# A change to a kernel

A Trainium2 kernel in raw Bass. Each change is traced through the code before it is run; then its result is given, and at the end why.

## The inputs

From the reference program:

~~~python
kernel_name = 'mk_audio_tower_d1_tok_audfeat512_r4_9bf9b0'
~~~

The reference program's inputs, by name, type and shape:

~~~text
x: float32 [32, 256, 64]
L0_tok_kernel: float32 [9, 64, 128]
L0_tok_bias: float32 [128]
L0_attn_in_proj_w: float32 [128, 644]
L0_attn_conv_w: float32 [384, 1, 4]
L0_attn_conv_b: float32 [384]
L0_attn_dt_bias: float32 [4]
L0_attn_A_log: float32 [4]
L0_attn_D_skip: float32 [4]
L0_attn_norm_w: float32 [256]
L0_attn_out_proj_w: float32 [256, 128]
L0_ffn_ln_in_g: float32 [128]
L0_ffn_ln_in_b: float32 [128]
L0_ffn_router_w: float32 [128, 16]
L0_ffn_router_b: float32 [16]
L0_ffn_ew1: float32 [16, 128, 512]
L0_ffn_eb1: float32 [16, 512]
L0_ffn_ew2: float32 [16, 512, 128]
L0_ffn_eb2: float32 [16, 128]
L0_ffn_sw1: float32 [128, 256]
L0_ffn_sb1: float32 [256]
L0_ffn_sw2: float32 [256, 128]
L0_ffn_sb2: float32 [128]
L0_ffn_ff_ln_g: float32 [128]
L0_ffn_ff_ln_b: float32 [128]
L0_ffn_ff_w1: float32 [128, 512]
L0_ffn_ff_b1: float32 [512]
L0_ffn_ff_w2: float32 [512, 128]
L0_ffn_ff_b2: float32 [128]
~~~

## The kernel

This version passes the check below. Parts that the changes do not touch are left out, as marked.

~~~python
import concourse.bass as bass
from concourse import mybir
from collections import namedtuple
from contextlib import ExitStack
Unit = namedtuple("Unit", "u n q")
def skewed(eng, body, units, turns=2):
    def unit(i, c):
        return Unit(turns * i + c, i + c // turns, c % turns)
    body(unit(0, 0), None, None)
    body(unit(0, 1), unit(0, 0), None)
    for c in range(turns):
        body(unit(0, c + 2), unit(0, c + 1), unit(0, c))
# ... lines 13 to 30 left out
def ahead(eng, front, back, units, lead, turns=2):
    def unit(i, c):
        return Unit(turns * i + c, i + c // turns, c % turns)
    def both(i, c):
# ... lines 35 to 48 left out
def later(eng, counter, value):
    if not isinstance(value, int) or value > 0:
        eng.wait_ge(counter, value)
def audio_tower(nc, x2, tok_kernel, tok_bias, in_proj, conv_w, conv_b, dt_bias, A_log, D_skip, norm_w,
# ... lines 53 to 56 left out
    i32 = mybir.dt.int32
# ... lines 58 to 60 left out
    ds = bass.ds
    SEQS, LIN, CIN, TAPS = 32, 256, 64, 9
    L = LIN - TAPS + 1
    F = 128
    CH = L // 2
    UNITS = SEQS // 2
    NCH = 2 * SEQS
    UT = 2 * L
    NH, HD, NS = 4, 64, 64
    DI = NH * HD
    KC = 4
    PADL = KC - 1
    E, DH, DSH = 16, 512, 256
    NF = DH // 128
    TEMP = 0.7
    EPS = 1e-5
    TOK_EPS = 1e-7
    LAM = 1.0 / (1.0 + TOK_EPS)
    T = SEQS * L
    BLK = 128
    NBLK = (2 * T) // BLK + E - 1
    CAP = (T // BLK + 1) * BLK
    SPARE = E + 1
    SLOTS = E * CAP + SPARE * BLK
# ... lines 85 to 88 left out
    GROUPS = [range(u, u + 2) for u in range(0, UNITS - 2, 2)] + [range(u, u + 1) for u in (UNITS - 2, UNITS - 1)]
    ROUTE_AT = [g[-1] + 4 for g in GROUPS[:-1]]
    EW = DH + NF + F
    x_slots = nc.dram_tensor("x_slots", (SLOTS, F + 1), fp32, kind="Internal").ap()
    y_tokens = nc.dram_tensor("y_tokens", (CH * 2 * NCH, F), fp32, kind="Internal").ap()
    ctx = ExitStack()
    with ctx:
        def sb(name, shape, dt=fp32):
            return ctx.enter_context(nc.sbuf_tensor(name, shape, dt))
# ... lines 98 to 123 left out
        b_s2 = sb("b_s2", [CH, F])
# ... lines 125 to 146 left out
        TABLE = sb("TABLE", [1, 6 * 128], i32)
        TAIL = sb("TAIL", [1, E], i32)
        st3 = sb("st3", [CH, 4, 6])
        mv3 = sb("mv3", [CH, 4, 2])
        ve3 = sb("ve3", [CH, 4])
        rs3 = sb("rs3", [CH, 4])
# ... lines 153 to 165 stand in the diff
        def take(parts, *shape):
            n = 1
# ... lines 168 to 171 left out
            assert pos[0] <= ARENA, pos[0]
# ... lines 173 to 224 left out
        ms = take(CH, 4)
# ... lines 226 to 269 left out
        slot_f = take(CH, 16)
# ... lines 271 to 308 left out
        psum = ctx.enter_context(nc.psum_tensor("psum", [128, 8, 512], fp32))
# ... lines 310 to 336 left out
        with nc.Block() as block:
# ... lines 338 to 356 left out
            def _(pool):
                nc.gpsimd.memset(zero_src[:, 0:F], 0.0)
                nc.gpsimd.memset(zero_src[:, F:F + 1].bitcast(i32), NO_ROW).then_inc(zeros_ready, 1)
                nc.gpsimd.memset(minus_half[:, :], -0.5)
# ... lines 361 to 367 stand in the diff
                nc.gpsimd.memset(ident[:, :], 0.0)
# ... lines 369 to 372 left out
                link(pool, pool_step, nc.gpsimd.iota(iota_r, pattern=[[CAP, E]], base=0, channel_multiplier=0))
# ... lines 374 to 407 left out
            def _(act):
# ... lines 409 to 418 left out
                for full, (hi, lo) in splits:
                    nc.scalar.activation(hi, full, ACT.Copy).then_inc(hi_ready, 1)
# ... lines 421 to 471 left out
        names = ("x_in0 x_in1 xT_psum hn_hi_ready xT_ready x_hi_ready convT_psum cT_ready conv_done tanh_done biased h_ready "
                 "stats_ready rstd_ready hn_ready hnT_psum hnT_ready pd_ready dtu_ready ip_ready ip_used "
                 "bc_psum bc_begun bc_used bct_ready nab_ready exp_ready dt_ready dec_ready px_ready xd_ready g_ready pb_ready scan_done "
                 "m_ready y_psum t_ready yg_ready sq_ready sq_summed po_ready pr_ready ms_ready rr_ready "
                 "po_used dve_link pool_link "
                 "spare_filled st_zeroed ve8_ready rs8_ready xst_ready hhT_psum hhT_ready lg_psum "
                 "lg_ready up_psum up_used ffn_scaled down_psum moe_ready staged mask_ready ranks_psum "
                 "slots_ready idx_ready seen_ready total_psum tail_ready entry_ready entry_psum "
                 "diff_ready gate_ready wload tails_filled")
        s = {n: sem("a_" + n) for n in names.split()}
        S = namedtuple("S", s)(**s)
# ... lines 483 to 489 stand in the diff
            return ROUTE_AT.index(t) if t in ROUTE_AT else None
        def chosen(t):
# ... lines 492 to 497 stand in the diff
            return slice(4 * F * u, 4 * F * (u + 1))
        with nc.Block() as block:
            x2t = x2.rearrange("(n p) c -> p n c", p=128)
            @block.sync
            def _(sp):
# ... lines 503 to 507 left out
                for dst, src in ((lng[:, :], ln_g), (lnb[:, :], ln_b), (rw[:, :], router_w),
                                 (rb[:, :], rows(router_b, CH)), (w_s1[:, :], sw1), (b_s1[:, :], sb1),
                                 (w_s2[:, :, :], sw2.rearrange("(c p) f -> p c f", p=128)),
                                 (b_s2[:, :], rows(sb2, CH)), (fg[:, :], ffg),
# ... lines 512 to 517 left out
                for n in range(SPARE):
                    sp.dma_start(x_slots[E * CAP + n * BLK:E * CAP + (n + 1) * BLK, :], zero_src[:, :])\
                        .then_inc(S.spare_filled, 16)
                for u in range(2, UNITS):
# ... lines 522 to 527 left out
                sp.wait_ge(S.ip_ready, 4 * UNITS)
                sp.wait_ge(S.pd_ready, UNITS)
# ... lines 530 to 532 left out
                sp.wait_ge(S.yg_ready, 2 * UNITS - 2)
                first_layers(LATE, E)
# ... lines 535 to 541 stand in the diff
                sp.wait_ge(S.spare_filled, 16 * SPARE)
                sp.wait_ge(S.wload, 16 * 5)
            @block.tensor
            def _(pe):
# ... lines 546 to 579 left out
                def dt_projection(b, t):
                    pe.wait_ge(S.hnT_ready, b + 1)
                    pe.wait_ge(S.tanh_done, b + 1)
                    later(pe, S.moe_ready, t - 3)
                    for j in range(4):
                        t0 = PADL + CH * (j % 2)
                        last = product(psum[0:CH, 1, 128 * j:128 * j + 128],
                                       [v[:, j // 2, t0:t0 + CH] for v in hnT2[b % 2]],
                                       [v[:, 516:644] for v in w_in2], True, True)
                    last.then_inc(S.pd_ready, 1)
                def bc_projection(b):
                    later(pe, S.ip_used, 4 * b)
                    product(psum[:, 3, 0:UT], [v[:, 512:640] for v in w_in2],
                            [v[:, :, PADL:] for v in hnT2[b % 2]], True, True).then_inc(S.bc_psum, 1)
                def projection(b, k, d):
# ... lines 595 to 599 left out
                    if k == 1:
                        pe.wait_ge(S.ip_used, 4 * b + 1)
                    if k == 2:
                        pe.wait_ge(S.bc_used, b + 1)
                    if k == 3:
                        pe.wait_ge(S.ip_used, 4 * b + 3)
                        if d is not None:
                            pe.wait_ge(S.up_used, 2 * d + 2)
# ... lines 608 to 611 left out
                    else:
                        for w in range(KC):
                            last = product(o, [v[:, w, part * 128:(part + 1) * 128] for v in w_tap2],
                                           [v[:, :, w:w + L] for v in hnT2[b % 2]], w == 0, w == KC - 1)
                    last.then_inc(S.ip_ready, 1)
                def x_rows(b):
                    pe.wait_ge(S.ip_used, 4 * b + 2)
                    later(pe, S.scan_done, 2 * b)
                    for j in range(4):
                        for k in range(2):
                            col = j * DI + k * 128
                            last = nc.tensor.transpose(psum[0:CH, 5 + col // 512,
                                                            col % 512:col % 512 + 128],
                                                       XT[b % 2][:, k, j * CH:(j + 1) * CH], ident[:, :])
# ... lines 626 to 632 stand in the diff
                    pe.wait_ge(S.bct_ready, c + 1)
                    t0 = n * L
                    nc.tensor.matmul(psum[0:CH, 4, 0:L], BT[c % 2][:, t0:t0 + CH], CT[c % 2][:, t0:t0 + L],
                                     start=True, stop=True)
                    nc.tensor.matmul(psum[0:CH, 4, L:L + CH], BT[c % 2][:, t0 + CH:t0 + L],
                                     CT[c % 2][:, t0 + CH:t0 + L], start=True, stop=True)\
                        .then_inc(S.g_ready, 1)
                def decays(c, n):
# ... lines 641 to 646 left out
                    for h in range(NH):
                        for k in range(2):
                            col = (h % 2) * L + k * CH
                            last = nc.tensor.transpose(psum[0:CH, 5 + h // 2, col:col + CH],
                                                       dec[c % 2][:, 2 * n + k, h:h + 1].to_broadcast([CH, CH]),
                                                       ident[0:CH, 0:CH])
                    last.then_inc(S.pb_ready, 1)
# ... lines 654 to 666 stand in the diff
                                                M1[:, h, :], start=False, stop=True)
# ... lines 668 to 673 stand in the diff
                                                    Yg[:, k, j * CH:(j + 1) * CH], w_out[:, k, :],
                                                    start=(k == 0), stop=(k == 1))
# ... lines 676 to 684 stand in the diff
                def hh_transposes(d, a, t):
                    pe.wait_ge(S.xst_ready, d + 1)
                    if a is not None:
                        pe.wait_ge(S.xT_ready, a + 1)
                    else:
                        pe.wait_ge(S.hnT_ready, UNITS)
# ... lines 691 to 696 left out
                def logits(d):
                    if d == 0:
                        pe.wait_ge(ld_ffn, 16 * 15)
                    pe.wait_ge(S.hhT_ready, d + 1)
                    for j in range(4):
                        last = nc.tensor.matmul(psum[0:CH, 0, j * E:(j + 1) * E],
                                                hhT[:, j * CH:(j + 1) * CH], rw[:, :], start=True, stop=True)
                    last.then_inc(S.lg_psum, 1)
                def shared_up(d, b):
                    if b is not None:
# ... lines 707 to 712 stand in the diff
                def shared_down(d, a, b):
                    if d == 0:
                        pe.wait_ge(S.ffn_scaled, 1)
                    pe.wait_ge(S.up_used, 2 * d + 2)
                    if a is not None:
                        pe.wait_ge(S.tanh_done, a + 1)
                    elif b is not None:
# ... lines 720 to 725 stand in the diff
                                                    SH[:, k, j * CH:(j + 1) * CH], w_s2[:, k, :],
                                                    start=(k == 0), stop=(k == 1))
                    last.then_inc(S.down_psum, 1)
                def ranks(m, d):
# ... lines 730 to 733 left out
                    later(pe, S.lg_ready, GROUPS[m][-1] + 1)
                    if m == len(GROUPS) - 1:
                        pe.wait_ge(S.slots_ready, m)
                    n = 4 * len(GROUPS[m])
# ... lines 738 to 741 left out
                                         start=False, stop=False)
# ... lines 743 to 749 stand in the diff
                    if b is not None: dt_projection(b, t); bc_projection(b)
                    if a is not None: x_transposes(a)
                    if b is not None: projection(b, 0, d)
                    if a is not None: conv(a, b)
                    if d is not None: hh_transposes(d, a, t)
                    if c is not None: mix(c, 0)
                    if a is not None: conv_rows(a)
                    if c is not None: scores(c, 1); decays(c, 1)
                    if m is not None: ranks(m, d)
# ... lines 759 to 778 stand in the diff
                last.then_inc(S.entry_psum, 1)
            @block.scalar
            def _(act):
                def x_copy(a):
                    act.wait_ge(S.xT_psum, a + 1)
                    later(act, S.convT_psum, a)
                    nc.scalar.activation(xT2[0][:, :, :], psum[:, 0, :].rearrange("p (b t) -> p b t", b=2),
                                         ACT.Copy).then_inc(S.x_hi_ready, 1)
                def convT_copy(a):
                    act.wait_ge(S.convT_psum, a + 1)
                    later(act, S.conv_done, a)
                    nc.scalar.activation(cT, psum[:, 1, 0:UT], ACT.Copy).then_inc(S.cT_ready, 1)
# ... lines 791 to 797 left out
                def relu(a):
                    act.wait_ge(S.biased, a + 1)
                    nc.scalar.activation(Hb[:, rows_of(a)], v_b, ACT.Relu).then_inc(S.h_ready, 1)
# ... lines 801 to 807 left out
                def normed(d):
                    act.wait_ge(S.rs8_ready, d + 1)
                    if d >= NXS:
                        act.wait_ge(scattered[d % NXS], 128 * (d // NXS))
                    for j in range(4):
                        last = nc.scalar.activation(x_st[d % NXS][0:CH, j, 0, 0:F],
                                                    Hb[:, 4 * F * d + j * F:4 * F * d + (j + 1) * F],
                                                    ACT.Identity, scale=rs8[:, 4 + j:5 + j], bias=nm2[:, j:j + 1])
                    last.then_inc(S.xst_ready, 1)
                def hnT_copy(a):
                    act.wait_ge(S.hnT_psum, a + 1)
                    later(act, S.ip_ready, 4 * (a - 1))
                    nc.scalar.activation(hnT2[a % 2][0][:, :, PADL:],
                                         psum[:, 0, 0:UT].rearrange("p (b t) -> p b t", b=2),
                                         ACT.Copy).then_inc(S.hn_hi_ready, 1)
                def silu(b, k):
# ... lines 824 to 828 left out
                    if what == "z":
                        nc.scalar.activation(Z[b % 2][:, part, :], i, ACT.Silu).then_inc(S.ip_used, 1)
                    else:
                        nc.scalar.activation(XT[b % 2][:, part, :], i, ACT.Silu, bias=cb[:, part:part + 1])\
                            .then_inc(S.ip_used, 1)
                def bc_begin(b):
                    act.wait_ge(S.bc_psum, b + 1)
                    later(act, S.bct_ready, b)
                    nc.scalar.activation(bc_sum.rearrange("p b t -> p (b t)"), psum[:, 3, 0:UT], ACT.Identity,
                                         scale=cw_bc[:, KC - 1:KC], bias=cb[:, 2:3]).then_inc(S.bc_begun, 1)
                def bc_silu(b):
                    act.wait_ge(S.bc_used, b + 1)
                    i = bc_sum.rearrange("p b t -> p (b t)")
                    nc.scalar.activation(BT[b % 2], i[0:64, :], ACT.Silu)
                    nc.scalar.activation(CT[b % 2], i[64:128, :], ACT.Silu).then_inc(S.bct_ready, 1)
                def square(c, n):
                    act.wait_ge(S.yg_ready, 2 * c + n + 1)
                    if n == 0:
                        later(act, S.pr_ready, c)
                    nc.scalar.activation(Sq[:, :, n * L:(n + 1) * L], Yg[:, :, n * L:(n + 1) * L],
                                         ACT.Square).then_inc(S.sq_ready, 1)
                def hhT_copy(d):
                    if d == 0:
                        act.wait_ge(ld_ffn, 16 * 15)
                    act.wait_ge(S.hhT_psum, d + 1)
                    nc.scalar.activation(hhT, psum[:, 0, 0:UT], ACT.Identity, scale=lng[:, 0:1],
                                         bias=lnb[:, 0:1]).then_inc(S.hhT_ready, 1)
                def stage(d):
                    act.wait_ge(S.xst_ready, d + 1)
                    if d < NXS:
                        act.wait_ge(S.st_zeroed, d + 1)
                    nc.scalar.activation(x_st[d % NXS][0:CH, :, :, F].bitcast(i32).rearrange("p j k -> p (j k)"),
                                         row_ids[:, 8 * d:8 * d + 8], ACT.Copy)
                    nc.scalar.activation(x_st[d % NXS][0:CH, :, 1, 0:F], x_st[d % NXS][0:CH, :, 0, 0:F],
                                         ACT.Copy).then_inc(S.staged, 1)
                def shared_silu(d):
                    later(act, S.down_psum, d)
                    for k in range(2):
# ... lines 867 to 882 stand in the diff
                    if d is not None: normed(d)
                    if b is not None: silu(b, 0)
                    if d is not None: stage(d)
                    if b is not None: bc_silu(b)
                    if a is not None: convT_copy(a)
                    if d is not None: hhT_copy(d)
                    if a is not None: tanh(a); relu(a)
                    if b is not None: silu(b, 1)
                    if c is not None: square(c, 0)
                    if b is not None: silu(b, 2)
                    if d is not None: shared_silu(d)
# ... lines 894 to 902 stand in the diff
            @block.gpsimd
            def _(pool):
                last_slot = pool.to_reg(SLOTS - 1)
                def add_bias(a):
                    pool.wait_ge(S.tanh_done, a + 1)
                    later(pool, S.h_ready, a)
                    nc.gpsimd.tensor_tensor(v_b.rearrange("p (j f) -> p j f", f=F),
                                            v_t.rearrange("p (j f) -> p j f", f=F),
                                            tokb[:, :].unsqueeze(1).broadcast_to([CH, 4, F]),
                                            ALU.add).then_inc(S.biased, 1)
                def exp_of(b):
                    pool.wait_ge(S.nab_ready, b + 1)
                    nc.gpsimd.tensor_tensor(ee, euler[0:CH, :], nab, ALU.pow).then_inc(S.exp_ready, 1)
# ... lines 916 to 922 left out
                def decay_of(b):
                    pool.wait_ge(S.dt_ready, b + 1)
                    later(pool, S.pb_ready, 2 * (b - 1))
                    link(pool, S.pool_link, nc.gpsimd.tensor_tensor(
                        dA, dt[b % 2], a_neg[:, :, :].rearrange("p j h -> p (j h)"), ALU.mult))
                    link(pool, S.pool_link, nc.gpsimd.tensor_tensor(ee2, euler[0:CH, :], dA, ALU.pow))
                    nc.gpsimd.tensor_tensor(dec[b % 2].rearrange("p j h -> p (j h)"), ee2, keep[:, :],
                                            ALU.mult).then_inc(S.dec_ready, 1)
                def gate(c, n):
                    pool.wait_ge(S.t_ready, 2 * c + n + 1)
                    if n == 0:
                        pool.wait_ge(S.ip_used, 4 * c + 4)
                        later(pool, S.po_ready, c)
                        later(pool, S.sq_ready, 2 * c)
                    nc.gpsimd.tensor_tensor(Yg[:, :, n * L:(n + 1) * L], Tg[:, :, n * L:(n + 1) * L],
                                            Z[c % 2][:, :, n * L:(n + 1) * L], ALU.mult)\
                        .then_inc(S.yg_ready, 1)
                def rr_of(c):
                    pool.wait_ge(S.ms_ready, c + 1)
                    nc.gpsimd.tensor_tensor(rr, ms, minus_half[0:CH, 0:4], ALU.pow).then_inc(S.rr_ready, 1)
                def rs8_of(c):
# ... lines 944 to 953 left out
                def scatter(u, js):
                    g = group_of(u)
                    if js[0] == 0:
                        pool.wait_ge(S.idx_ready, g + 1)
# ... lines 958 to 960 left out
                    for j in js:
                        for k in range(2):
# ... lines 963 to 972 stand in the diff
                    if v is not None and v < UNITS - 5: scatter(v, (2, 3))
                    if a is not None: add_bias(a)
                    if c is not None: gate(c, 0)
# ... lines 976 to 991 stand in the diff
            def _(dve):
# ... lines 993 to 1015 left out
                def dt_first(b):
# ... lines 1017 to 1026 left out
                def dt_rest(b):
# ... lines 1028 to 1039 left out
                def bc_taps(b):
                    dve.wait_ge(S.bc_begun, b + 1)
                    u = psum[:, 3, 0:UT].rearrange("p (b t) -> p b t", b=2)
                    for back in range(1, KC):
                        o = bc_sum[:, :, back:]
                        last = V.scalar_tensor_tensor(o, u[:, :, 0:L - back], cw_bc[:, KC - 1 - back:KC - back], o,
# ... lines 1046 to 1049 left out
                def x_scale(b):
                    dve.wait_ge(S.px_ready, b + 1)
                    dve.wait_ge(S.dt_ready, b + 1)
                    later(dve, S.y_psum, 2 * b)
                    V.tensor_tensor(Xd.rearrange("p j (h d) -> p (j h) d", d=HD),
                                    psum[0:CH, 5:7, :].rearrange("p k (g d) -> p (k g) d", d=HD),
                                    dt[b % 2].unsqueeze(2).broadcast_to([CH, 4 * NH, HD]),
                                    ALU.mult).then_inc(S.xd_ready, 1)
                def long_scans(c, n):
                    dve.wait_ge(S.pb_ready, 2 * c + n + 1)
                    for g in range(2):
                        V.tensor_tensor_scan(
                            L0.rearrange("p h t -> p (h t)")[:, g * 2 * L:(g + 1) * 2 * L],
                            psum[0:CH, 5 + g, 0:2 * L], diag2.rearrange("p h t -> p (h t)"),
                            0.0, ALU.mult, ALU.add)
                def short_scans(c, n):
                    for h in range(NH):
                        col = (h % 2) * L + CH
                        last = V.tensor_tensor_scan(L1[:, h, :], psum[0:CH, 5 + h // 2, col:col + CH],
                                                    ident[0:CH, 0:CH], 0.0, ALU.mult, ALU.add)
                    last.then_inc(S.scan_done, 1)
                def decayed_scores(c, n):
                    w = 2 * c + n
                    dve.wait_ge(S.scan_done, w + 1)
                    dve.wait_ge(S.g_ready, w + 1)
                    later(dve, S.y_psum, w)
                    V.tensor_tensor(M0, L0, psum[0:CH, 4, 0:L].unsqueeze(1).broadcast_to([CH, NH, L]),
                                    ALU.mult)
                    V.tensor_tensor(M1, L1, psum[0:CH, 4, L:L + CH].unsqueeze(1)
                                    .broadcast_to([CH, NH, CH]), ALU.mult).then_inc(S.m_ready, 1)
                def skip_add(c, n):
                    w = 2 * c + n
                    dve.wait_ge(S.y_psum, w + 1)
                    if n == 0:
                        later(dve, S.yg_ready, 2 * c)
# ... lines 1085 to 1091 stand in the diff
                    V.tensor_tensor(Sq[:, 0, :], Sq[:, 0, :], Sq[:, 1, :], ALU.add)\
# ... lines 1093 to 1099 stand in the diff
                    dve.wait_ge(S.po_ready, c + 1)
                    for j in range(4):
                        row = Hb[:, 4 * F * c + j * F:4 * F * c + (j + 1) * F]
                        last = V.scalar_tensor_tensor(row, psum[0:CH, 7, j * F:(j + 1) * F],
                                                      rr[:, j:j + 1], row, ALU.mult, ALU.add)
                    last.then_inc(S.po_used, 1)
                def new_stats(c):
                    dve.wait_ge(S.po_used, c + 1)
# ... lines 1108 to 1117 left out
                    V.tensor_scalar(ve8[:, 0:4], var, EPS, None, ALU.add)
                    V.tensor_scalar(ve8[:, 4:8], var, 1.0 + EPS, EPS * EPS, ALU.mult, ALU.add)\
                        .then_inc(S.ve8_ready, 1)
                def logits(d):
                    dve.wait_ge(S.lg_psum, d + 1)
                    V.tensor_tensor(LG[:, 4 * E * d:4 * E * (d + 1)].rearrange("p (j e) -> p j e", e=E),
# ... lines 1124 to 1129 stand in the diff
                    over_e = lambda v: v.unsqueeze(2).broadcast_to([CH, n, E])
                    rev = rev_iota[0:CH, :].unsqueeze(1).broadcast_to([CH, n, E])
                    lg = LG[:, g.start * E:g.stop * E].rearrange("p (g e) -> p g e", e=E)
                    first, second = oh[:, 0:n, 0, :], oh[:, 0:n, 1, :]
                    kk, ll, kx = key[:, 0:n, :], lg2[:, 0:n, :], k1[:, 0:n]
                    if "first" in parts:
                        dve.wait_ge(S.lg_ready, GROUPS[m][-1] + 1)
# ... lines 1137 to 1140 left out
                        own(V.tensor_tensor(first, rev, over_e(kx), ALU.is_equal))
                        own(V.scalar_tensor_tensor(ll, first, -3.0e38, lg, ALU.mult, ALU.add))
                    if "second" in parts:
# ... lines 1144 to 1147 left out
                        own(V.tensor_tensor(second, rev, over_e(kx), ALU.is_equal))
                        V.tensor_tensor(mask[:, 0:n * E].rearrange("p (g e) -> p g e", e=E), first, second,
                                        ALU.add).then_inc(S.mask_ready, 1)
                def slots(m):
                    n = 4 * len(GROUPS[m])
                    dve.wait_ge(S.ranks_psum, m + 1)
                    V.tensor_tensor(slot[:, 0:n, :],
                                    psum[0:CH, 0, 128:128 + n * E].rearrange("p (g e) -> p g e", e=E),
                                    region[0:CH, :].unsqueeze(1).broadcast_to([CH, n, E]), ALU.add)\
# ... lines 1157 to 1162 left out
                    for k in range(2):
                        last = V.tensor_tensor(pick[:, 0:2 * n, :].rearrange("p (g k) e -> p g k e", k=2)[:, :, k, :],
# ... lines 1165 to 1180 stand in the diff
                        V.tensor_scalar(b_s2[:, :], b_s2[:, :], 0.25, None, ALU.mult)
# ... lines 1182 to 1184 left out
                    if c is not None: long_scans(c, 0)
                    if b is not None: dt_first(b)
                    if a is not None: x_rest(a)
                    if c is not None: short_scans(c, 0); decayed_scores(c, 0)
                    if b is not None: bc_taps(b)
                    if b is not None: dt_rest(b)
                    if c is not None: skip_add(c, 0); long_scans(c, 1); short_scans(c, 1); decayed_scores(c, 1)
                    if a is not None: stats(a)
# ... lines 1193 to 1209 stand in the diff
                V.tensor_scalar(rows_over, blocks, -float(BLK), float(CAP), ALU.mult, ALU.add)
                own(V.tensor_tensor_scan(cumP, blocks, blocks, 0.0, ALU.add, ALU.max))
                own(V.tensor_tensor(le, cumP.unsqueeze(1).broadcast_to([128, 2, E]),
                                    block_no[:, :].unsqueeze(2).broadcast_to([128, 2, E]), ALU.is_le))
                own(V.tensor_tensor(led, le, rows_over.unsqueeze(1).broadcast_to([128, 2, E]), ALU.mult))
                own(V.tensor_reduce(ends, le, AX.X, ALU.add))
                own(V.tensor_reduce(moved, led, AX.X, ALU.add))
                V.scalar_tensor_tensor(entry[:, 0:2], block_no[:, :], float(BLK), moved, ALU.mult, ALU.add)
# ... lines 1218 to 1221 left out
                V.tensor_tensor(lgv, lgv, m1[:, :].unsqueeze(2).broadcast_to([CH, NCH, E]), ALU.subtract)
# ... lines 1223 to 1227 left out
                own(V.reciprocal(VAL[:, 0, :], gsum))
# ... lines 1229 to 1238 stand in the diff
                at[0] = done
# ... lines 1240 to 1245 left out
        names = "xT_psum hT_ready w1_ready up_psum eh_ready down_psum yo_ready"
# ... lines 1247 to 1249 left out
        with nc.Block() as block:
            @block.sync
            def _(sp):
                def load(t):
                    row = sp.value_load(TABLE[0:1, ds(t.u + XROW, 1)], min_val=0, max_val=SLOTS - BLK)
                    later(sp, y_stored[t.q], 16 * t.n)
                    sp.dma_start(xb[t.q], x_slots[ds(row, BLK), :]).then_inc(x_here[t.q], 16)
                streamed(sp, load, NBLK, 8)
            @block.tensor
            def _(pe):
                def body(a, b, c):
# ... lines 1261 to 1276 left out
                    if c:
# ... lines 1278 to 1284 left out
                        last.then_inc(X.down_psum, 1)
# ... lines 1286 to 1298 left out
            def _(pool):
                last_row = pool.to_reg(CH * 2 * NCH - 1)
                def scatter(t):
                    pool.wait_ge(X.yo_ready, t.u + 1)
                    pool.sem_inc(pool_turns)
                    nc.gpsimd.indirect_dma_start(
                        out=y_tokens, out_offset=bass.IndirectOffsetOnAxis(ap=xb[t.q][:, F:F + 1].bitcast(i32), axis=0),
                        in_=YO[t.q], in_offset=None, bounds_check=last_row, oob_is_err=False)\
                        .then_inc(y_stored[t.q], 16)
# ... lines 1308 to 1311 left out
            def _(dve):
                def body(t, _, c):
                    if t:
# ... lines 1315 to 1317 left out
                        nc.vector.tensor_copy(w1_blk[t.q % 4], w1[:, ds(at, EW)]).then_inc(X.w1_ready, 1)
# ... lines 1319 to 1322 left out
                    if c:
                        dve.wait_ge(X.down_psum, c.u + 1)
# ... lines 1325 to 1333 left out
        with nc.Block() as block:
            outv = out.rearrange("(g p) f -> p g f", p=CH)
            @block.sync
            def _(sp):
# ... lines 1338 to 1350 left out
                for q in range(2):
                    sp.wait_ge(stored[q], 32 * (UNITS // 2))
# ... lines 1353 to 1373 left out
            def _(dve):
                step_begin, step = stepper(dve, D.dve_own)
                def mixture(a):
# ... lines 1377 to 1397 left out
                    nc.vector.tensor_scalar(ve3[:, :], mv3[:, :, 1], EPS, None, ALU.add).then_inc(D.ve_ready, 1)
# ... lines 1399 to 1405 left out
                def final(c):
                    dve.wait_ge(D.down_psum, c.u + 1)
# ... lines 1408 to 1419 left out
            def _(pe):
                def body(a, b, c):
# ... lines 1422 to 1428 left out
                    if c:
                        pe.wait_ge(D.up_used, 4 * c.u + 4)
# ... lines 1431 to 1436 left out
                        last.then_inc(D.down_psum, 1)
# ... lines 1438 to 1444 left out
            def _(act):
                def body(a, b, c):
                    if b:
# ... lines 1448 to 1454 left out
                        for k in range(NF):
# ... lines 1456 to 1458 left out
                            nc.scalar.activation(FH[:, k, :], psum[:, 1 + k, 0:UT], ACT.Silu,
                                                 bias=b_f1[:, k:k + 1]).then_inc(D.up_used, 1)
# ... lines 1461 to 1493 left out
~~~

## The check

Each version is built for the chip and then run in the instruction-level simulator with its race detector on. The run must end, and the outputs must be finite and agree with the reference within bounds. A version can fail by a data race, a semaphore race, a deadlock, NaN or inf, wrong values, a read of memory that it has not written, or a refusal by the build. The simulator fills memory that was never written with NaN and refuses most reads of bytes that still belong to an earlier tile.

## Change 1, to the kernel above

~~~diff
--- before.py
+++ after.py
@@ -153,13 +153,13 @@
         ve8 = sb("ve8", [CH, 8])
         rs8 = sb("rs8", [CH, 8])
         zero_src = sb("zero_src", [128, F + 1])
-        idx = [sb(f"idx{q}", [128, 16], i32) for q in range(2)]
+        idx = [sb(f"idx{q}", [128, 16], i32) for q in range(3)]
         seen = sb("seen", [CH, E])
         seen16 = sb("seen16", [CH, E], bf16)
         Hb = sb("Hb", [CH, NCH * F])
         MOE = sb("MOE", [CH, UNITS * 512])
         LG = sb("LG", [CH, NCH * E])
-        ARENA = 31536
+        ARENA = 31520
         arena_at = nc.sbuf_base
         arena = sb("arena", [128, ARENA])
         pos = [0]
@@ -361,7 +361,7 @@
                 nc.gpsimd.memset(euler[:, :], EXP1)
                 nc.gpsimd.memset(eps_row[:, :], EPS)
                 nc.gpsimd.memset(ones_col[:, :], 1.0)
-                for q in range(2):
+                for q in range(3):
                     nc.gpsimd.memset(idx[q][:, :], NO_ROW)
                 nc.gpsimd.memset(ones_sq[:, :], 1.0)
                 nc.gpsimd.memset(band, 1.0)
@@ -483,7 +483,7 @@
         x_in = (S.x_in0, S.x_in1)
         scattered = [sem(f"scattered{q}") for q in range(NXS)]
         chunks = (("x", 0, 2), ("x", 1, 2), ("z", 0, 3), ("z", 1, 3))
-        STEPS = UNITS + 6
+        LAST = UNITS - 1
         def at(t, lag):
             return t - lag if 0 <= t - lag < UNITS else None
         def routed(t):
@@ -492,6 +492,8 @@
             return [m for m in range(len(GROUPS) - 1) if t == GROUPS[m][-1] + 3]
         def routed_before(t):
             return len([m for m in ROUTE_AT if m < t])
+        def sums_bank(c):
+            return 1 if c >= LAST - 1 else 4
         def group_of(u):
             return [u in g for g in GROUPS].index(True)
         def rows_of(u):
@@ -535,7 +537,7 @@
                 sp.wait_ge(S.po_used, UNITS)
                 first_layers(0, LATE)
                 sp.wait_ge(S.tail_ready, 1)
-                for e in range(E):
+                for e in range(E // 2):
                     to = sp.value_load(TAIL[0:1, e:e + 1], min_val=0, max_val=E * CAP - BLK)
                     sp.dma_start(x_slots[ds(to, BLK), :], zero_src[:, :]).then_inc(S.tails_filled, 16)
                 sp.wait_ge(S.tails_filled, 16 * E)
@@ -626,7 +628,9 @@
                     last.then_inc(S.px_ready, 1)
                 def scores(c, n):
                     w = 2 * c + n
-                    if n == 0:
+                    if n == 0 and c == LAST:
+                        pe.wait_ge(S.m_ready, w)
+                    elif n == 0:
                         later(pe, S.ms_ready, c)
                     else:
                         pe.wait_ge(S.m_ready, w)
@@ -654,13 +658,16 @@
                 def mix(c, n):
                     w = 2 * c + n
                     pe.wait_ge(S.m_ready, w + 1)
-                    if n == 0:
+                    if c == LAST:
+                        pe.wait_ge(S.up_used, 2 * c - 2)
+                        pe.wait_ge(S.ip_used, 4 * c + (2, 4)[n])
+                    elif n == 0:
                         later(pe, S.po_used, c)
                     else:
                         pe.wait_ge(S.t_ready, w)
                     for h in range(NH):
                         p, k = (h % 2) * 64, h // 2
-                        o = psum[p:p + 64, 7, k * L:(k + 1) * L]
+                        o = psum[p:p + 64, 2 + n if c == LAST else 7, k * L:(k + 1) * L]
                         nc.tensor.matmul(o, Xd[:, 2 * n, h * HD:(h + 1) * HD], M0[:, h, :],
                                          start=True, stop=False)
                         last = nc.tensor.matmul(o[:, CH:L], Xd[:, 2 * n + 1, h * HD:(h + 1) * HD],
@@ -668,6 +675,8 @@
                     last.then_inc(S.y_psum, 1)
                 def output(c):
                     pe.wait_ge(S.yg_ready, 2 * c + 2)
+                    if c == LAST:
+                        pe.wait_ge(S.po_used, c)
                     for j in range(4):
                         for k in range(2):
                             last = nc.tensor.matmul(psum[0:CH, 7, j * F:(j + 1) * F],
@@ -676,9 +685,13 @@
                     last.then_inc(S.po_ready, 1)
                 def row_sums(c):
                     pe.wait_ge(S.sq_summed, c + 1)
-                    pe.wait_ge(S.m_ready, 2 * c + 2)
-                    for j in range(4):
-                        last = nc.tensor.matmul(psum[0:CH, 4, 480 + j:481 + j],
+                    if c >= LAST - 1:
+                        pe.wait_ge(S.moe_ready, LAST - 1)
+                        later(pe, S.ms_ready, c)
+                    else:
+                        pe.wait_ge(S.m_ready, 2 * c + 2)
+                    for j in range(4):
+                        last = nc.tensor.matmul(psum[0:CH, sums_bank(c), 480 + j:481 + j],
                                                 Sq[:, 0, j * CH:(j + 1) * CH], ones_col[:, :],
                                                 start=True, stop=True)
                     last.then_inc(S.pr_ready, 1)
@@ -707,6 +720,7 @@
                         pe.wait_ge(S.ip_used, 4 * b + 3)
                     else:
                         later(pe, S.up_used, 2 * d)
+                        pe.wait_ge(S.t_ready, 2 * UNITS)
                     for k in range(2):
                         nc.tensor.matmul(psum[:, 2 + k, 0:UT], w_s1[:, k * 128:(k + 1) * 128], hhT,
                                          start=True, stop=True).then_inc(S.up_psum, 1)
@@ -720,6 +734,7 @@
                         pe.wait_ge(S.dtu_ready, b + 1)
                     else:
                         later(pe, S.moe_ready, d)
+                        pe.wait_ge(S.ms_ready, UNITS)
                     for j in range(4):
                         for k in range(2):
                             last = nc.tensor.matmul(psum[0:CH, 1, j * F:(j + 1) * F],
@@ -743,7 +758,7 @@
                     nc.tensor.matmul(o.rearrange("p (g e) -> p g e", e=E),
                                      ones_sq[:, 0:CH], seen16[:, :].unsqueeze(1).broadcast_to([CH, n, E]),
                                      start=False, stop=True).then_inc(S.ranks_psum, 1)
-                for t in range(STEPS):
+                for t in range(UNITS):
                     a, b, c, d = at(t, 0), at(t, 1), at(t, 2), at(t, 3)
                     m = routed(t)
                     if c is not None: decays(c, 0); scores(c, 0)
@@ -759,20 +774,56 @@
                     if d is not None: logits(d)
                     if b is not None: projection(b, 1, None); projection(b, 2, None); x_rows(b)
                     if d is not None: shared_up(d, b)
-                    if d == UNITS - 1: ranks(len(GROUPS) - 1, d)
                     if c is not None: mix(c, 1)
                     if b is not None: projection(b, 3, d)
                     if d is not None: shared_down(d, a, b)
                     if c is not None: output(c)
                     if a is not None: hn_transposes(a, d, t)
                     if c is not None: row_sums(c)
+                p, q, r = LAST - 2, LAST - 1, LAST
+                m = len(GROUPS) - 3
+                dt_projection(r, UNITS)
+                decays(q, 0); scores(q, 0)
+                projection(r, 0, p)
+                hh_transposes(p, None, UNITS)
+                bc_projection(r)
+                logits(p)
+                projection(r, 1, None)
+                mix(q, 0)
+                decays(q, 1); scores(q, 1)
+                ranks(m, p)
+                x_rows(r)
+                mix(q, 1)
+                decays(r, 0)
+                projection(r, 2, None)
+                shared_up(p, r)
+                scores(r, 0)
+                projection(r, 3, p)
+                shared_down(p, None, r)
+                decays(r, 1)
+                output(q)
+                mix(r, 0)
+                scores(r, 1)
+                row_sums(q)
+                mix(r, 1)
+                output(r); row_sums(r)
+                hh_transposes(q, None, UNITS + 1)
+                logits(q)
+                shared_up(q, None)
+                ranks(m + 1, q)
+                shared_down(q, None, None)
+                hh_transposes(r, None, UNITS + 2)
+                logits(r)
+                shared_up(r, None)
+                ranks(m + 2, r)
+                shared_down(r, None, None)
                 pe.wait_ge(S.seen_ready, len(GROUPS))
                 pe.wait_ge(S.lg_ready, UNITS)
-                pe.wait_ge(S.moe_ready, UNITS)
                 nc.tensor.matmul(psum[:, 0, 0:E], ones_sq[:, :], seen16[:, :], start=True, stop=True)\
                     .then_inc(S.total_psum, 1)
                 pe.wait_ge(S.entry_ready, 1)
                 pe.wait_ge(S.up_used, 2 * UNITS)
+                pe.wait_ge(S.moe_ready, UNITS)
                 for n in range(6):
                     last = nc.tensor.transpose(psum[0:1, 1 + n // 4, n % 4 * 128:(n % 4 + 1) * 128],
                                                entry[:, n:n + 1], ident[:, :])
@@ -867,16 +918,13 @@
                         act.wait_ge(S.up_psum, 2 * d + k + 1)
                         nc.scalar.activation(SH[:, k, :], psum[:, 2 + k, 0:UT], ACT.Silu,
                                              bias=b_s1[:, k:k + 1]).then_inc(S.up_used, 1)
-                def shared_out(d):
-                    act.wait_ge(S.down_psum, d + 1)
-                    nc.scalar.activation(MOE[:, rows_of(d)], psum[0:CH, 1, :], ACT.Copy).then_inc(S.moe_ready, 1)
                 def residual_input(d):
                     act.wait_ge(S.rs8_ready, d + 1)
                     for j in range(4):
                         h = Hb[:, 4 * F * d + j * F:4 * F * d + (j + 1) * F]
                         nc.scalar.activation(h, h, ACT.Identity, scale=r1p[:, 4 * d + j:4 * d + j + 1],
                                              bias=nmr[:, 4 * d + j:4 * d + j + 1])
-                for t in range(STEPS):
+                for t in range(UNITS):
                     a, b, c, d = at(t, 0), at(t, 1), at(t, 2), at(t, 3)
                     if b is not None: bc_begin(b)
                     if a is not None: x_copy(a)
@@ -894,9 +942,37 @@
                     if a is not None: norm(a)
                     if c is not None: square(c, 1)
                     if b is not None: silu(b, 3)
-                    if d is not None: shared_out(d)
                     if a is not None: hnT_copy(a)
                     if d is not None: residual_input(d)
+                p, q, r = LAST - 2, LAST - 1, LAST
+                normed(p)
+                silu(r, 0)
+                bc_begin(r)
+                hhT_copy(p)
+                stage(p)
+                silu(r, 1)
+                square(q, 0)
+                bc_silu(r)
+                square(q, 1)
+                silu(r, 2)
+                shared_silu(p)
+                silu(r, 3)
+                residual_input(p)
+                square(r, 0); square(r, 1)
+                normed(q)
+                hhT_copy(q)
+                stage(q)
+                shared_silu(q)
+                residual_input(q)
+                normed(r)
+                hhT_copy(r)
+                stage(r)
+                shared_silu(r)
+                residual_input(r)
+                act.wait_ge(S.tail_ready, 1)
+                for e in range(E // 2, E):
+                    to = act.value_load(TAIL[0:1, e:e + 1], min_val=0, max_val=E * CAP - BLK)
+                    act.dma_start(x_slots[ds(to, BLK), :], zero_src[:, :]).then_inc(S.tails_filled, 16)
                 act.wait_ge(S.diff_ready, 1)
                 nc.scalar.activation(LG[:, :], LG[:, :], ACT.Exp, scale=1.0 / TEMP)
                 nc.scalar.activation(e2, gsum, ACT.Exp, scale=1.0 / TEMP).then_inc(S.gate_ready, 1)
@@ -963,10 +1039,10 @@
                             col = 8 * (u - GROUPS[g][0]) + 2 * j + k
                             nc.gpsimd.indirect_dma_start(
                                 out=x_slots, out_offset=bass.IndirectOffsetOnAxis(
-                                    ap=idx[g % 2][:, col:col + 1], axis=0),
+                                    ap=idx[g % 3][:, col:col + 1], axis=0),
                                 in_=x_st[u % NXS][:, j, k, :], in_offset=None,
                                 bounds_check=last_slot, oob_is_err=False).then_inc(scattered[u % NXS], 16)
-                for t in range(STEPS):
+                for t in range(UNITS):
                     a, b, c, u, v = at(t, 0), at(t, 1), at(t, 2), at(t, 5), at(t, 6)
                     early = u is not None and u < UNITS - 5
                     if b is not None: exp_of(b)
@@ -976,16 +1052,28 @@
                     if b is not None: decay_of(b)
                     if a is not None: rstd_of(a)
                     if c is not None: gate(c, 1)
-                    if c == UNITS - 1: scatter(UNITS - 4, (0, 1))
                     if early: scatter(u, (0,))
                     if c is not None: rr_of(c)
-                    if c == UNITS - 1: scatter(UNITS - 4, (2,))
                     if early: scatter(u, (1,))
                     if c is not None: rs8_of(c)
-                    if u == UNITS - 5: scatter(u, range(4))
-                scatter(UNITS - 4, (3,))
-                for u in range(UNITS - 3, UNITS):
-                    scatter(u, range(4))
+                p, q, r = LAST - 2, LAST - 1, LAST
+                exp_of(r)
+                scatter(LAST - 5, (2, 3))
+                decay_of(r)
+                scatter(LAST - 4, (0,))
+                gate(q, 0)
+                scatter(LAST - 4, (1, 2, 3))
+                gate(q, 1)
+                scatter(LAST - 3, range(4))
+                rr_of(q)
+                gate(r, 0); gate(r, 1)
+                rs8_of(q)
+                rr_of(r)
+                scatter(p, (0,))
+                rs8_of(r)
+                scatter(p, (1, 2, 3))
+                scatter(q, range(4))
+                scatter(r, range(4))
                 for q in range(NXS):
                     pool.wait_ge(scattered[q], 128 * len(range(q, UNITS, NXS)))
             @block.vector
@@ -1085,7 +1173,7 @@
                     for k in range(2):
                         last = V.scalar_tensor_tensor(
                             Tg[:, k, n * L:(n + 1) * L], XT[c % 2][:, k, n * L:(n + 1) * L], d_col[:, k:k + 1],
-                            psum[:, 7, k * L:(k + 1) * L], ALU.mult, ALU.add)
+                            psum[:, 2 + n if c == LAST else 7, k * L:(k + 1) * L], ALU.mult, ALU.add)
                     last.then_inc(S.t_ready, 1)
                 def sum_squares(c):
                     dve.wait_ge(S.sq_ready, 2 * c + 2)
@@ -1093,7 +1181,7 @@
                         .then_inc(S.sq_summed, 1)
                 def mean_squares(c):
                     dve.wait_ge(S.pr_ready, c + 1)
-                    V.tensor_scalar(ms, psum[0:CH, 4, 480:484], 1.0 / DI, EPS, ALU.mult, ALU.add)\
+                    V.tensor_scalar(ms, psum[0:CH, sums_bank(c), 480:484], 1.0 / DI, EPS, ALU.mult, ALU.add)\
                         .then_inc(S.ms_ready, 1)
                 def residual(c):
                     dve.wait_ge(S.rr_ready, c + 1)
@@ -1124,6 +1212,12 @@
                                     psum[0:CH, 0, 0:4 * E].rearrange("p (j e) -> p j e", e=E),
                                     rb[:, :].unsqueeze(1).broadcast_to([CH, 4, E]),
                                     ALU.add).then_inc(S.lg_ready, 1)
+                def shared_out(d):
+                    dve.wait_ge(S.down_psum, d + 1)
+                    V.tensor_tensor(MOE[:, rows_of(d)].rearrange("p (j f) -> p j f", f=F),
+                                    psum[0:CH, 1, :].rearrange("p (j f) -> p j f", f=F),
+                                    b_s2[:, :].unsqueeze(1).broadcast_to([CH, 4, F]), ALU.add)\
+                        .then_inc(S.moe_ready, 1)
                 def choose(m, parts):
                     n = 4 * len(GROUPS[m])
                     g = slice(4 * GROUPS[m][0], 4 * GROUPS[m][0] + n)
@@ -1165,16 +1259,16 @@
                                                oh[:, 0:n, k, :], slot[:, 0:n, :], ALU.mult)
                     own(last)
                     own(V.tensor_reduce(slot_f[:, 0:2 * n], pick[:, 0:2 * n, :], AX.X, ALU.add))
-                    for u in (GROUPS[m - 2] if m > 1 else ()):
+                    for u in (GROUPS[m - 3] if m > 2 else ()):
                         dve.wait_ge(scattered[u % NXS], 128 * (u // NXS + 1))
-                    V.tensor_copy(idx[m % 2][0:CH, 0:2 * n], slot_f[:, 0:2 * n]).then_inc(S.idx_ready, 1)
+                    V.tensor_copy(idx[m % 3][0:CH, 0:2 * n], slot_f[:, 0:2 * n]).then_inc(S.idx_ready, 1)
                 V.memset(factor[:, :, 0:1], 0.0)
                 for k in range(NK):
                     V.memset(coef[:, :, k:k + 1], 1.0 / ((2 * (NK - 1 - k) + 1) * 4 ** (NK - 1 - k)))
                 for q in range(NXS):
                     V.memset(x_st[q].rearrange("p j k f -> p (j k f)")[96:128, :], 0.0)\
                         .then_inc(S.st_zeroed, 1)
-                for t in range(STEPS):
+                for t in range(UNITS):
                     a, b, c, d = at(t, 0), at(t, 1), at(t, 2), at(t, 3)
                     if t == 3:
                         dve.wait_ge(ld_ffn, 16 * 15)
@@ -1193,17 +1287,47 @@
                     if d is not None: logits(d)
                     if m is not None: slots(m)
                     for n in chosen(t): choose(n, ("first",))
-                    if d == UNITS - 1: choose(len(GROUPS) - 1, ("first", "second")); slots(len(GROUPS) - 1)
                     if c is not None: skip_add(c, 1)
                     if b is not None: x_scale(b)
+                    if d is not None: shared_out(d)
                     if c is not None: sum_squares(c)
                     for n in chosen(t): choose(n, ("second",))
                     if a is not None: hn_rest(a)
                     if c is not None: mean_squares(c); residual(c)
                     if c is not None: new_stats(c)
+                p, q, r = LAST - 2, LAST - 1, LAST
+                m = len(GROUPS) - 3
+                both = ("first", "second")
+                dt_first(r)
+                long_scans(q, 0); short_scans(q, 0); decayed_scores(q, 0)
+                dt_rest(r)
+                logits(p); choose(m, both)
+                long_scans(q, 1); short_scans(q, 1)
+                skip_add(q, 0)
+                slots(m)
+                decayed_scores(q, 1)
+                x_scale(r)
+                bc_taps(r)
+                skip_add(q, 1)
+                long_scans(r, 0); short_scans(r, 0)
+                sum_squares(q)
+                decayed_scores(r, 0)
+                long_scans(r, 1); short_scans(r, 1)
+                shared_out(p)
+                decayed_scores(r, 1)
+                mean_squares(q)
+                skip_add(r, 0)
+                residual(q)
+                skip_add(r, 1)
+                new_stats(q)
+                sum_squares(r); mean_squares(r); residual(r); new_stats(r)
+                logits(q); choose(m + 1, both); slots(m + 1)
+                shared_out(q)
+                logits(r); choose(m + 2, both); slots(m + 2)
                 dve.wait_ge(S.total_psum, 1)
                 own(V.tensor_copy(cnt, psum[:, 0, 0:E]))
                 V.tensor_tensor(TAIL[:, :], cnt[0:1, :], region[0:1, :], ALU.add).then_inc(S.tail_ready, 1)
+                shared_out(r)
                 own(V.tensor_scalar(t0_, cnt, (BLK - 1) / 2.0, 1.0 / BLK, ALU.add, ALU.mult))
                 own(V.tensor_scalar(t1_, t0_, 8388608.0, None, ALU.add))
                 own(V.tensor_scalar(blocks, t1_, -8388608.0, None, ALU.add))
@@ -1229,10 +1353,6 @@
                 V.tensor_tensor(VAL[:, 1, :], e2, VAL[:, 0, :], ALU.mult)
                 V.tensor_copy(w1.rearrange("p (e h) -> p e h", e=E)[:, :, DH:DH + NF],
                               b_e1[:, :].rearrange("p (e k) -> p e k", e=E))
-                dve.wait_ge(S.moe_ready, UNITS)
-                for u in range(UNITS):
-                    v = MOE[:, rows_of(u)].rearrange("p (j f) -> p j f", f=F)
-                    V.tensor_tensor(v, v, b_s2[:, :].unsqueeze(1).broadcast_to([CH, 4, F]), ALU.add)
         def stepper(eng, counter):
             at = [0]
             def begin(done):
~~~

### Trace

1. The diff in order.
- `idx` goes from 2 to 3 buffers, `ARENA` loses 16 floats, and the memset loop covers 3.
- `STEPS` goes; `LAST` = 15 and `sums_bank` (1 for units 14 and 15, else 4) are new.
- SP fills tails 0..7, ACT 8..15, both on `tails_filled`.
- `scores`, `mix`, `output` and `row_sums` get new waits. Mix 15 uses banks 2 and 3; sums 14 and 15 use bank 1.
- `shared_up`/`shared_down` wait for `t_ready` 32 and `ms_ready` 16 when no b is given.
- All loops stop at t=15, and hand-ordered tails follow on PE, ACT, Pool and DVE.
- PE's `moe_ready` wait moves below the total.
- `shared_out` moves from ACT to DVE and adds `b_s2`; the final bias loop goes.
- The slot index uses g % 3 with reuse distance 3.

2. Space and coverage. `idx` adds 16 int32 per partition and the arena gives back 16 fp32, so the sum is unchanged. UNITS = 16. GROUPS are [0,1]..[12,13],[14],[15], nine of them. ROUTE_AT = 5,7,9,11,13,15,17,18. The loop ends with a=15, b=14, c=13, d=12 and m=5. The tails must supply b=15, c=14,15, d=13,14,15 and m=6,7,8; PE, ACT and DVE list each once. Pool's loop ends with unit 10 parts 0 and 1, and unit 9 parts 2 and 3; its tail supplies 10 (2,3), then 11 to 15 complete.

3. Index reuse. `slots(6)` waits for units 6 and 7, `slots(7)` for 8 and 9, `slots(8)` for 10 and 11. Those are the last users of the same `idx[m % 3]`, and Pool issues 11 before any tail wait beyond gate(14,0). Pool needs `idx_ready` 7 for unit 12, given by `slots(6)`, which stands before skip_add(14,1) on DVE. NXS is defined in left-out lines. At NXS 3, normed(13) needs unit 10, which Pool scatters right after exp_of(15). That is no cycle.

4. Is there a cycle in the first half of the tail? DVE logits(13) needs hhT, so ACT silu(15,0) and bc_begin(15); PE issues projection(15,0) and bc_projection(15) before logits(13). x_rows(15) needs `scan_done` 30, from short_scans(14,1), whose decays(14,1) stands earlier on PE. x_scale(15) needs `y_psum` 30, mix(14,1), which needs `m_ready` 30 and `t_ready` 29; both precede x_scale on DVE. bc_silu(15) needs bc_taps, which follows. Everything advances.

5. Second half. scores(15,0) waits `m_ready` 30; shared_up(13,15) waits `ip_used` 63, silu(15,2), behind square(14,1), which gate(14,1) feeds. row_sums(14) waits `moe_ready` 14, DVE's shared_out(13), after scans whose decays(15,0), scores(15,0) and decays(15,1) PE has already issued. decayed_scores(15,1) needs `y_psum` 31 and `g_ready` 32: mix(15,0) and scores(15,1) precede row_sums(14). residual(14) needs rr_of(14), and Pool reaches it after unit 12. output(15) waits `po_used` 15. The tail is live.

6. Banks 2 and 3 in mix 15. Bank 2 was last used by shared_up(13), k=0; `up_used` 28 and `ip_used` 62 close it. Bank 3 was last used by projection(15,3); `ip_used` 64 closes that. The next writer, shared_up(14), waits `t_ready` 32, after both skip_adds. Bank 1: sums of 14 start after `moe_ready` 14, sums of 15 after `ms_ready` 15, and shared_down(14) after `ms_ready` 16. Bank 4 for scores(15,0) no longer holds sums of 14, and scores(14,0) already waited `ms_ready` 14. These moves hold.

7. `shared_out` on DVE reads one PSUM input and `b_s2` from SBUF, which is legal. `b_s2` is scaled by 0.25 ahead of the first call at t=3. The sum equals the old copy plus later addition. The `tails_filled` total remains 16*16 across both issuers, and SP waits for it all.

8. Bank 0 holds hh transposes (columns 0..495), logits (0..63) and ranks (from 128). Question: does each new hh transpose wait until DVE `slots` has read the ranks? The available count is `routed_before(t)`, `m < t` over ROUTE_AT. The calls now pass UNITS+1 = 17 for unit 14 and UNITS+2 = 18 for unit 15. These give 6 and 7. In the old loop, ranks(6) ran at t=17 after that step's hh_transposes, and ranks(7) at t=18 after unit 15's hh_transposes, so 6 and 7 sufficed. The new order issues ranks(6) before hh_transposes(14) and ranks(7) before hh_transposes(15), so the needed counts are 7 and 8.

9. Unit 14: hh_transposes waits `xst_ready` 15, from normed(14), from `rs8_ready` 15, from new_stats(14), which is after `slots(6)` on DVE. That chain closes the hole indirectly.

10. Unit 15: hh_transposes waits `xst_ready` 16, from normed(15), from `rs8_ready` 16, from new_stats(15). On DVE that stands before "logits(q); choose(m + 1, both); slots(m + 1)", so it says nothing of slots(7). `hnT_ready` 16 is old. Between ranks(7) and hh_transposes(15) PE runs shared_down(14): `up_used` 30 (ACT shared_silu(14)), `moe_ready` 14 (shared_out(13)) and `ms_ready` 16, all of which can be met before slots(7). normed(15)'s scatter wait concerns older units. ranks(8)'s "pe.wait_ge(S.slots_ready, m)" comes only afterwards.

11. The remaining waits of hh_transposes are in left-out lines. A wait on `lg_ready` up to 15 would not help, since logits(14) also precedes slots(7). A `slots_ready` wait from `routed_before(t)` gives 7 where 8 is needed. So PE writes bank 0, columns 0..495, while DVE may still read psum[0:CH, 0, 128:144] for slots(7). The Trainium skill's PSUM page makes TensorE writing and VectorE reading one bank and quadrant at once an error, so a semaphore is required.

12. The total matmul into bank 0 waits `seen_ready` 9; whether that follows the read of slots(8) is in left-out lines. The bank 1/2 entry transposes wait `moe_ready` 16 and `up_used` 32.

13. Forecast: the tail advances, and its bank 1 to 3 moves are covered. The fault met first should be the unordered pair hh_transposes(15) against slots(7) on bank 0, a data race. The remaining doubt is the left-out body of hh_transposes.

Verdict before the run: it fails with a data race (chance of passing: 22 in 100).

### Result

The version failed with a data race.

~~~text
RaceCondition: Single-core race (core 0)
WRITE(arena) without proper synchronization with prior op READ(arena) which is DVE instruction #1157, but this WRITE is only synchronized with DVE instructions through #1155.
Prior Instruction I-7328 : DVE TensorTensor wait:S[a_y_psum]>=30 out=[dt.float32@arena_set+2240:[[31520, 124], [1, 992]]] in=[dt.float32@arena_set+752:[[31520, 124], [1, 992]], dt.float32@psum_set+2048:[[4096, 124], [0, 4], [1, 248]]] op=AluOpType.mult 
Current Instruction I-7331 : DVE TensorScalarPtr wait:S[a_pb_ready]>=32 out=[dt.float32@arena_set+752:[[31520, 124], [1, 496]]] in=[dt.float32@psum_set+2560:[[4096, 124], [1, 496]], 0, dt.float32@arena_set:[[31520, 124], [1, 496]]] op0=AluOpType.mult reverse0=False op1=AluOpType.add reverse1=False apply_transpose=False is_tensor_scalar_addr=False is_scalar_tensor_tensor=True is_tensor_tensor_scan=True negate_second_output=False 
~~~

## Trying a fix

The prior DVE instruction is the `M0` product of `decayed_scores(15, 0)` (`a_y_psum` >= 30), which reads `L0`. The current one is the first scan of `long_scans(15, 1)` (`a_pb_ready` >= 32), which overwrites `L0`. In the loop `skip_add(c, 0)` stood between them, so its `y_psum` wait covered `m_ready`. The DVE tail drops that, and PE issues `decays(r, 1)` before `mix(r, 0)`, so `pb_ready` 32 follows no `m_ready` 31; queue order is not enough. `long_scans` must wait for `m_ready` 2 * c + n. This keeps the new order, and `M1` raising it also covers `L1`. The same slip sits in PE's tail: `hh_transposes(r, ...)` follows `ranks(m + 1, q)` with no printed wait for `slots(7)` reading bank 0 (steps 10 and 11); `slots_ready` 8 is needed.

~~~diff
--- before.py
+++ after.py
@@ -813,4 +813,5 @@
                 ranks(m + 1, q)
                 shared_down(q, None, None)
+                pe.wait_ge(S.slots_ready, m + 2)
                 hh_transposes(r, None, UNITS + 2)
                 logits(r)
@@ -1145,4 +1146,5 @@
                                     ALU.mult).then_inc(S.xd_ready, 1)
                 def long_scans(c, n):
+                    later(dve, S.m_ready, 2 * c + n)
                     dve.wait_ge(S.pb_ready, 2 * c + n + 1)
                     for g in range(2):
~~~

Count 31 of `m_ready` comes from the instruction after the `M0` read, so both `L0` and `L1` are free before they are rewritten. The wait names only increments already issued on DVE, so it cannot deadlock. `slots(7)` needs only `ranks(7)`, issued earlier on PE, so `slots_ready` 8 can arrive. No buffer or space changes. The remaining risk is another fault later in the tail, in left-out bodies such as `rs8_of`, `new_stats` or `slots`. Chance of passing: 77 in 100.

The patched version passed the check.

The pass confirms both waits together; the patched version was not run on a chip. The `m_ready` wait cures the reported race and keeps the tail's order. The `slots_ready` hunk gives up overlap of `hh_transposes(15)` with the bank 0 read of `slots(7)`; no run tested it alone, and its need rests on left-out lines. "needs only `ranks(7)`" is false: `slots(7)` stands behind `choose(7, both)` and waits for the scatters of units 8 and 9.

## Why change 1 failed

The run's message shows the deciding rule: on DVE, reuse of a scratch buffer for new data needs a proved order, even for a write after a read. Before the change the proof came through PE, from `mix` by way of `skip_add`. The Trainium skill's VectorE page measures a same-engine read after a write; for this write after a read, harm on a chip stays unclear.

The trace in hindsight. The forecast of a data race was right, but by a wrong cause. Step 13 decided it, "hh_transposes(15) against slots(7) on bank 0", and is false as the fault met first. Steps 4 and 5 tested the same DVE sequence for progress and not for reuse of `L0`. Step 11's "psum[0:CH, 0, 128:144]" is false: n = 4 and E = 16 give columns 128 to 191. The bank 0 doubt rested on the left-out body of `hh_transposes`. The patched version orders that pair with a wait for `slots_ready` 8, but no run shows the pair as a race. Step 3's NXS value was an assumption.

To carry over. When a loop is unrolled into a hand-ordered tail, list each scratch buffer's last read and next write even on one engine, and find the wait whose chain of increments proves the read finished; a block moved from between them may have carried it.
